# A change to a kernel

A Trainium2 kernel in raw Bass. Each change is traced through the code before it is run; then its result is given, and at the end why.

## The inputs

From the reference program:

~~~python
kernel_name = 'mk_gnn_resnorm_d1_gnn_r32_07c37c'
_drawn_inputs = setup_inputs
def setup_inputs(seed: int=0):
    np.random.seed(seed)
    _w = jnp.asarray
    def _rec_inputs():
        import jax
        import jax.numpy as jnp
        _gk = jax.random.key(seed)
        x = -0.000202 + 1 * jax.random.normal(jax.random.fold_in(_gk, 1), (50000, 128), jnp.float32)
        src = jax.random.randint(jax.random.fold_in(_gk, 2), (25000,), 0, 50000, jnp.int32)
        dst = jnp.minimum((50000 * jax.random.uniform(jax.random.fold_in(_gk, 3), (25000,)) ** 2.0).astype(jnp.int32), 49999)
        _o = jnp.argsort(dst, stable=True)
        src = src[_o]
        dst = dst[_o]
        return (x, src, dst)
    x, src, dst = _rec_inputs()
    def _L0_gnn_setup():
        import jax, jax.numpy as jnp
        import numpy as np
        N, E, D, H = (50000, 25000, 128, 4)
        DH = D // H
        BN_EPS = 1e-05
        key = jax.random.key(seed)
        ks = jax.random.split(key, 16)
        s = 0.02
        inp = {'x': jax.random.normal(ks[0], (N, D), dtype=jnp.float32), 'edge_index': jax.random.randint(ks[1], (2, E), 0, N, dtype=jnp.int64), 'Wk': jax.random.normal(ks[2], (D, D), dtype=jnp.float32) * s, 'bk': jnp.zeros((D,), jnp.float32), 'Wm': jax.random.normal(ks[3], (D, D), dtype=jnp.float32) * s, 'bm': jnp.zeros((D,), jnp.float32), 'Wq': jax.random.normal(ks[4], (D, D), dtype=jnp.float32) * s, 'bq': jnp.zeros((D,), jnp.float32), 'W1': jax.random.normal(ks[5], (D, D), dtype=jnp.float32) * s, 'b1': jnp.zeros((D,), jnp.float32), 'gamma': jnp.ones((D,), jnp.float32), 'beta': jnp.zeros((D,), jnp.float32), 'W2': jax.random.normal(ks[6], (D, D), dtype=jnp.float32) * s, 'b2': jnp.zeros((D,), jnp.float32)}
        return inp
    _L0_gnn_all = _L0_gnn_setup()
    _L0_gnn_in = {k: v for k, v in _L0_gnn_all.items() if k in ('Wk', 'bk', 'Wm', 'bm', 'Wq', 'bq', 'W1', 'b1', 'gamma', 'beta', 'W2', 'b2')}
    del _L0_gnn_all
    return {'x': x, 'src': src, 'dst': dst, 'L0_gnn_Wk': _L0_gnn_in['Wk'], 'L0_gnn_bk': _L0_gnn_in['bk'], 'L0_gnn_Wm': _L0_gnn_in['Wm'], 'L0_gnn_bm': _L0_gnn_in['bm'], 'L0_gnn_Wq': _L0_gnn_in['Wq'], 'L0_gnn_bq': _L0_gnn_in['bq'], 'L0_gnn_W1': _L0_gnn_in['W1'], 'L0_gnn_b1': _L0_gnn_in['b1'], 'L0_gnn_gamma': _L0_gnn_in['gamma'], 'L0_gnn_beta': _L0_gnn_in['beta'], 'L0_gnn_W2': _L0_gnn_in['W2'], 'L0_gnn_b2': _L0_gnn_in['b2']}
def setup_inputs(seed=0):
    import zlib
    import numpy as np
    out = dict(_drawn_inputs(seed))
    spreads = {'L0_gnn_bk': (0.0, 0.8),
     'L0_gnn_bm': (0.0, 0.1),
     'L0_gnn_bq': (0.0, 0.8),
     'L0_gnn_b1': (0.0, 0.8),
     'L0_gnn_gamma': (1.0, 0.547),
     'L0_gnn_beta': (0.0, 0.503),
     'L0_gnn_b2': (0.0, 0.1)}
    factors = {'L0_gnn_Wk': 8.0, 'L0_gnn_Wq': 8.0}
    for name, (base, spread) in spreads.items():
        noise = np.random.default_rng([zlib.crc32(name.encode()), seed]).standard_normal(out[name].shape)
        drawn = base * np.exp(spread * noise) if base else spread * noise
        out[name] = jnp.asarray(drawn.astype(out[name].dtype))
    for name, factor in factors.items():
        out[name] = (out[name] * factor).astype(out[name].dtype)
    return out
~~~

## The kernel

This version passes the check below. Parts that the changes do not touch are left out, as marked.

~~~python
import math
from contextlib import ExitStack
import concourse.bass as bass
from concourse import mybir
F32 = mybir.dt.float32
BF16 = mybir.dt.bfloat16
I32 = mybir.dt.int32
U16 = mybir.dt.uint16
ALU = mybir.AluOpType
ACT = mybir.ActivationFunctionType
AX = mybir.AxisListType
N = 50000
E = 25000
D = 128
H = 4
DH = D // H
EPS = 1e-5
P = 128
TILES = -(-E // P)
U = 7
GROUPS = TILES // U
GW = U * P
ROWS = TILES * P
SORT = 256
SR = TILES // 2
LP = E // SORT
CN = 14
CHUNK = P * CN
# ... lines 29 to 36 stand in the diff
EARLY = 19
PLACE = 17
SHADE = 24
EXTRA = {8: 24, 11: 25, 14: 26, 17: 27}
BLANK = 7
WIDE = SORT + P
ROOM = 8224
LOW = -1.0e30
SKIP = 100000
HALF = N // 2
assert CHUNKS == GROUPS
TAIL = 4
TURNS = [(min(c * CHUNK, N - CHUNK), CN) for c in range(CHUNKS - 1, 0, -1)] + [(P * TAIL, CN - TAIL), (0, TAIL)]
# ... lines 50 to 56 stand in the diff
    return sum(len(pieces(i)) for i in range(k))
def open_below(g):
    return min([TURNS[k][0] for k in range(DENSE_TURNS) if after(k) < GROUPS - 1 - g])
def build(nc, x, src, dst, Wk, bk, Wm, bm, Wq, bq, W1, b1, gamma, beta, W2, b2, y):
    ctx = ExitStack()
    with ctx:
        def sb(name, shape, dt=F32):
            return ctx.enter_context(nc.sbuf_tensor(name, shape, dt))
        def sem(name):
            return ctx.enter_context(nc.semaphore(name))
        z_d = nc.dram_tensor("z_d", [N, D], F32).ap()
        alpha_d = nc.dram_tensor("alpha_d", [ROWS, H], F32).ap()
        same_d = nc.dram_tensor("same_d", [P * SORT], BF16).ap()
        last_d = nc.dram_tensor("last_d", [P * SORT], BF16).ap()
        ident = sb("ident", [P, P])
# ... lines 72 to 74 left out
        sel = sb("sel", [3 * 32, GW], BF16)
# ... lines 76 to 86 left out
        big = sb("big", [P, ROWS])
# ... lines 88 to 92 left out
        rows = sb("rows", [P, 5, GW])
        ringA = sb("ringA", [P, 2, GW])
        ringB = sb("ringB", [P, 2, GW])
        zring = sb("zring", [P, 4, GW])
        flags = sb("flags", [P, 2, GW + 2], BF16)
        small = sb("small", [P, H])
        stage = sb("stage", [P, 2], I32)
        sc = sb("sc", [P, GROUPS * 32 + 4])
        gs = sb("gs", [P, H * TILES])
        sums = sb("sums", [P, 2, GROUPS])
# ... lines 103 to 109 left out
        lnst = sb("lnst", [P, 4, CN * 6])
        lnsm = sb("lnsm", [P, 4, 8, CN])
        rest_row = lnst[:, :, :].rearrange("p a n -> p (a n)")[0:1, 0:2 * D]
# ... lines 113 to 138 left out
        raw = area[:, 0:2 * SORT].bitcast(I32)
        turn = area[:, 2304:2304 + 5 * SORT].rearrange("p (k n) -> p k n", k=5)
        moved = area[:, 0:3 * WIDE].rearrange("p (a n) -> p a n", a=3)
        far = [area[:, (3 + i) * WIDE:(4 + i) * WIDE].bitcast(I32) for i in range(2)]
        going = area[:, 5 * WIDE:6 * WIDE].bitcast(I32)
        loose = area[:, 2304:2304 + 6 * SORT].rearrange("p (a n) -> p a n", a=6)
        seg, fwd, bwd = (area[:, i * (H + 1) * SORT:(i + 1) * (H + 1) * SORT] for i in range(3))
        both = room[:, 3 * (H + 1) * SORT:3 * (H + 1) * SORT + 4 * SORT]
        negs = key
        spots = t1[:, 0:4 * PT]
        xin = [room[:, i * CW:(i + 1) * CW] for i in range(4)]
        alpha_t = xin[3].bitcast(BF16)
        whole = sc[:, 0:GROUPS * 32].rearrange("p (g c) -> p g c", c=32)
        parts = xin[2][:, 0:3 * 16 * GROUPS].bitcast(BF16).rearrange("p (g a c) -> p g a c", a=3, c=32)
        late_flags = sc[:, :].bitcast(BF16)[:, 0:2 * (GW + 2)].rearrange("p (a n) -> p a n", a=2)
# ... lines 154 to 161 stand in the diff
        counted = sc[:, 2 * TILES:2 * TILES + 1]
        weight = gs[:, 0:2 * PT * H].rearrange("p (a t h) -> p a t h", a=2, h=H)
        score = gs[:, 2 * PT * H:4 * PT * H].rearrange("p (a h t) -> p a h t", a=2, h=H)
        PS = [ctx.enter_context(nc.psum_tensor(f"ps{i}", [P, 1024], F32)) for i in range(4)]
        turned_weights = [PS[n][0:96, 0:GW] for n in (0, 1, 3, 1)]
        first_z = [(PS[0][:, 512:512 + D], 0, 1), (PS[1][:, 0:3 * D], 1, 4), (PS[1][:, 512:512 + 3 * D], 4, U)]
        cells = [PS[2][:, 0:512], PS[2][:, 512:1024], PS[3][:, 0:512], PS[3][:, 512:1024]]
        pace = {n: sem(f"pace_{n}") for n in ("pool", "act", "dve", "pe")}
        lists_in, weights_in, biases_in = sem("lists_in"), sem("weights_in"), sem("biases_in")
        consts = sem("consts")
        consts2 = sem("consts2")
        raw_clear = sem("raw_clear")
        order_pe, order_dve = sem("order_pe"), sem("order_dve")
        dve_step, act_step, pool_step = sem("dve_step"), sem("act_step"), sem("pool_step")
        sorted_keys, shifted, marks, turned = sem("sorted_keys"), sem("shifted"), sem("marks"), sem("turned")
# ... lines 177 to 189 left out
        gen_ready, gen_in, gen_pe, gen_act, gen_dve, gen_done, gen_out = (
            sem(n) for n in ("gen_ready", "gen_in", "gen_pe", "gen_act", "gen_dve", "gen_done", "gen_out"))
        soft_pe, soft_dve, soft_act, soft_exp = (sem(n) for n in ("soft_pe", "soft_dve", "soft_act", "soft_exp"))
        weights_ready = sem("weights_ready")
        ones_made, ones_out = sem("ones_made"), sem("ones_out")
        a_out, a_all = sem("a_out"), sem("a_all")
        a_in = [sem(f"a_in{n}") for n in range(4)]
        f_in = [sem(f"f_in{h}") for h in range(4)]
        l_in = [sem(f"l_in{h}") for h in range(4)]
        ended_made, h_moved = sem("ended_made"), sem("h_moved")
        total_ready, total_made = sem("total_ready"), sem("total_made")
        rest_split = sem("rest_split")
        at_split, at_made, at_kept, spread, o_made = sem("at_split"), sem("at_made"), sem("at_kept"), sem("spread"), sem("o_made")
        run_sums = sem("run_sums")
        h_made, h_kept = sem("h_made"), sem("h_kept")
# ... lines 205 to 213 stand in the diff
        z_first = sem("z_first")
        e_relu, e_made, z_kept = sem("e_relu"), sem("e_made"), sem("z_kept")
        e_out = [sem(f"e_out{h}") for h in range(4)]
        def hold(eng, name, s, value):
            if isinstance(value, int):
                if value > 0:
                    eng.wait_ge(s, value)
            else:
                eng.wait_ge(s, value)
                eng.sem_inc(pace[name], 1)
        class Steps:
            def __init__(self, eng, name, s):
                self.eng, self.name, self.sem, self.n, self.local = eng, name, s, 0, 0
            def __call__(self, ins):
                ins.then_inc(self.sem, 1)
# ... lines 229 to 250 left out
        def group(t, g):
            return t[:, g * GW:(g + 1) * GW]
# ... lines 253 to 271 left out
        def split_weights(eng, step, whole, n):
            v, w = whole[:, n * U:(n + 1) * U, :], parts[:, n * U:(n + 1) * U, :, :]
# ... lines 274 to 284 left out
        def turn_nodes(t, k):
            first, n = TURNS[k]
            return t[first:first + P * n, :].rearrange("(p n) d -> p (n d)", p=P)
        block = ctx.enter_context(nc.Block())
        @block.sync
        def _(sp):
# ... lines 291 to 304 left out
            sp.dma_start(same_d.rearrange("(p n) -> p n", p=P), same16).then_inc(marks_out, 16)
            sp.dma_start(last_d.rearrange("(p n) -> p n", p=P), last16).then_inc(marks_out, 16)
            sp.wait_ge(marks_out, 32)
            def load_last(g):
                if g >= BLANK + 4:
                    sp.wait_ge(ended_made, g - 3 - BLANK)
                sp.dma_start(last[g % 4][:, :],
                             last_d[g * GW:g * GW + GW].partition_broadcast(P)).then_inc(l_in[g % 4], 16)
            def load_flags(g):
                if 4 <= g < BLANK + 4:
                    sp.wait_ge(h_kept, g - 3)
                if g >= BLANK + 4:
                    sp.wait_ge(run_sums, g - 3)
                sp.dma_start(flag[g % 4][:, 0:GW + 1],
                             same_d[g * GW:g * GW + GW + 1].partition_broadcast(P)).then_inc(f_in[g % 4], 16)
# ... lines 320 to 328 stand in the diff
                if c == CHUNKS - 1:
                    sp.wait_ge(zeroed, 16 * (CHUNKS - 1))
                sp.dma_start(nodes(z_d, c), zring[:, 0:2, :].rearrange("p a n -> p (a n)")).then_inc(zeroed, 16)
            sp.wait_ge(a_all, 1)
            for n in range(4):
                sp.dma_start(whole[:, n * U:(n + 1) * U, 0:U * H],
                             alpha_d.rearrange("(p g t) h -> p g (t h)", p=P, t=U)[:, n * U:(n + 1) * U, :])\
                  .then_inc(a_in[n], 16)
            sp.wait_ge(at_split, 1)
            sp.wait_ge(rest_split, 3)
            load_flags(2)
            load_flags(3)
            sp.wait_ge(at_made, 4)
            for g in range(BLANK, BLANK + 4):
                load_last(g)
            for g in range(4, GROUPS):
                load_flags(g)
                if g >= BLANK + 4:
                    load_last(g)
                if g in (14, 20):
                    load_x((g - 14) // 6)
            sp.wait_ge(spread, GROUPS)
# ... lines 351 to 376 stand in the diff
                    sp.wait_ge(e_out[h], 16 * U * (GROUPS // 4))
# ... lines 378 to 385 stand in the diff
            step = Steps(pool, "pool", pool_step)
            step(pool.memset(ident[:, :], 0.0))
            step(pool.memset(down[:, :], 0.0))
            step(pool.memset(up[:, :], 0.0))
            step(pool.memset(heads[:, :], 0.0))
            step(pool.memset(turn, 1.0))
            step(pool.memset(signs[:, :], 1.0))
            step(pool.memset(epsc[:, :], EPS))
            step(pool.iota(sign_i[:, 0:1], [[0, 1]], base=0, channel_multiplier=1))
            step.settle()
            for m, base in ((ident, 0), (down, 1), (up, -1)):
                step(pool.affine_select(out=m[:, :], in_=m[:, :], compare_op=ALU.not_equal, fill=1.0, base=base,
                                        pattern=[[-1, P]], channel_multiplier=1))
            step.settle()
            for h in range(H):
# ... lines 401 to 415 left out
            for g in range(GROUPS - 1):
                step(pool.memset(bound[:, g * U:(g + 1) * U], float(open_below(g))))
            step(pool.memset(bound[:, (GROUPS - 1) * U:TILES], float(N)))
            step(pool.memset(zring[:, 0:2, :], 0.0))
# ... lines 420 to 423 left out
            for q in range(3):
                own = sel[32 * q:32 * q + 32, :]
                step(pool.affine_select(out=own, in_=own, compare_op=ALU.is_ge, fill=0.0, base=0,
                                        pattern=[[1, GW]], channel_multiplier=-DH))
                step.settle()
                step(pool.affine_select(out=own, in_=own, compare_op=ALU.is_ge, fill=0.0, base=DH - 1,
                                        pattern=[[-1, GW]], channel_multiplier=DH))
# ... lines 431 to 434 left out
            def fetch(slot, table, t, done):
                for k in range(U):
                    pool.indirect_dma_start(out=rows[:, slot, k * D:(k + 1) * D], out_offset=None, in_=x[:, :],
                                            in_offset=column(table, t + k)).then_inc(done, 16)
            def fetch_messages(g):
# ... lines 440 to 444 left out
                fetch(slot_of(g), src_i, g * U, m_in[slot_of(g)])
# ... lines 446 to 451 left out
            with pool.If(many > 0):
                pool.wait_ge(gen_ready, 1)
                def pick(f):
# ... lines 455 to 457 left out
                    for a in range(2):
                        pool.indirect_dma_start(out=rows[:, 0, a * D:(a + 1) * D], out_offset=None, in_=x[:, :],
                                                in_offset=column(stage, a)).then_inc(gen_in, 16)
                step.loop(pool, 0, SORT, pick)
            step.n, step.local = before
            with pool.Else():
                for k in range(BLOCKS):
                    if k >= 2:
                        pool.wait_ge(p_turned, k - 1)
                    fetch(k % 2, pair_i[:, k % 3, :], (k // 3) * U, p_in[k % 2])
# ... lines 468 to 473 left out
            with pool.If(many > 0):
                def give(f):
# ... lines 476 to 480 left out
                    pool.indirect_dma_start(out=alpha_d[:, :], out_offset=column(stage, 0), in_=small[:, :],
                                            in_offset=None, bounds_check=ROWS - 2,
# ... lines 483 to 486 left out
            with pool.Else():
                for t in range(PT):
                    for a in range(2):
                        pool.indirect_dma_start(out=alpha_d[:, :], out_offset=column(back_i[:, a, :], t),
                                                in_=weight[:, a, t, :], in_offset=None, bounds_check=ROWS - 2,
# ... lines 492 to 499 left out
            for g in range(SHADE, GROUPS - 1):
                fetch_messages(g)
            left = GROUPS - 1
            pool.wait_ge(m_turned, slot_before(left) + 1)
            pool.wait_ge(zeroed, 16 * CHUNKS)
            for g in range(BLANK, GROUPS):
                pool.wait_ge(run_sums, g + 1)
                pool.wait_ge(l_in[g % 4], ((g - BLANK) // 4 + 1) * 16)
                if g >= BLANK + 2:
                    pool.wait_ge(h_made, g - 1)
                pool.tensor_tensor(ended[:, g % 2, :], ringB[:, g % 2, :], last[g % 4][:, :],
                                   ALU.mult).then_inc(ended_made, 1)
                k = g - BLANK
                if k < U:
                    pool.indirect_dma_start(out=rows[:, slot_of(left), k * D:(k + 1) * D], out_offset=None, in_=x[:, :],
                                            in_offset=column(src_i, left * U + k)).then_inc(m_in[slot_of(left)], 16)
            pool.wait_ge(zeroed, 16 * CHUNKS)
            for s in range(GROUPS):
                if s:
                    pool.wait_ge(z_kept, s)
                for k in range(U):
# ... lines 521 to 527 stand in the diff
            act.wait_ge(biases_in, 16 * 7)
            act.wait_ge(consts2, 1)
            def messages(g):
                p = g % 2
                act.wait_ge(m_turned, g + 1)
                if g >= 2:
                    act.wait_ge(m_made, g - 1)
                act.activation(ringA[:, p, :], PS[2 * p][:, 0:GW], ACT.Identity).then_inc(mx_kept, 1)
                act.dma_start(nodes(z_d, g), zring[:, 0:2, :].rearrange("p a n -> p (a n)")).then_inc(zeroed, 16)
                act.wait_ge(m_made, g + 1)
                act.activation(group(big, g), PS[2 * p + 1][:, 0:GW], ACT.Identity,
                               bias=bmc[:, 0:1]).then_inc(m_kept, 1)
            def extra_turned(g, at):
                act.wait_ge(m_turned, g + 1)
                act.activation(ringA[:, 0, :], PS[2 * (1 - at % 2) + 1][:, 0:GW], ACT.Identity).then_inc(mx_kept, 1)
            def extra_made(g, at):
                act.wait_ge(m_made, g + 1)
                act.activation(group(big, g), PS[2 * (1 - at % 2) + 1][:, 0:GW], ACT.Identity,
# ... lines 546 to 550 left out
            with act.If(many > 0):
                with act.Fori(0, SORT) as f:
                    hold(act, "act", gen_pe, 3 * f + 1)
                    act.activation(ringA[:, 0, 0:2 * D], PS[0][:, 0:2 * D], ACT.Identity).then_inc(gen_act, 1)
                act.wait_ge(soft_act, 1)
                act.activation(both[:, 0:H * SORT], both[:, 0:H * SORT], ACT.Exp).then_inc(soft_exp, 1)
            with act.Else():
                for k in range(BLOCKS):
# ... lines 559 to 562 left out
                    act.activation(ringA[:, p, :], PS[2 * p][:, 0:GW], ACT.Identity).then_inc(px_kept, 1)
                    if is_query(k):
# ... lines 565 to 568 left out
                        act.activation(zring[:, 2 + j % 2, :], PS[2 * p + 1][:, 0:GW], ACT.Identity,
# ... lines 570 to 575 left out
            def square(g):
                if g >= 2:
                    act.wait_ge(squares, g - 1)
                if g < BLANK:
                    act.wait_ge(h_kept, g + 1)
                    act.activation(zring[:, 2 + g % 2, :], group(big, g), ACT.Square,
                                   accum_out=sums[:, 1, g:g + 1]).then_inc(squares, 1)
                    return
                h = PS[2 * (g % 2) + 1][:, 0:GW]
                act.wait_ge(h_made, g + 1)
                act.activation(zring[:, 2 + g % 2, :], h, ACT.Square,
                               accum_out=sums[:, 1, g:g + 1]).then_inc(squares, 1)
                act.activation(group(big, g), h, ACT.Identity).then_inc(h_moved, 1)
            for n in range(4):
                act.wait_ge(at_made, n + 1)
                act.activation(alpha_t[0:96, n * GW:(n + 1) * GW], turned_weights[n], ACT.Identity)\
                   .then_inc(at_kept, 1)
            for g in range(GROUPS - 2):
# ... lines 594 to 598 left out
            late = act.value_load(late_i[0:1, 0:1], min_val=0, max_val=ROWS)
            def settle():
                square(GROUPS - 2)
                square(GROUPS - 1)
                act.wait_ge(bn_var, 1)
                act.activation(bn[:, 3:4], bn[:, 2:3], ACT.Sqrt, bias=epsc[:, 0:1]).then_inc(bn_sd, 1)
                act.wait_ge(bn_bias, 1)
                act.activation(bn[:, 8:9], bn[:, 7:8], ACT.Relu).then_inc(bn_rest, 1)
                act.wait_ge(zeroed, 16 * CHUNKS)
            def relu(s):
                if s >= 2:
                    act.wait_ge(e_made, s + 1)
                h = group(big, GROUPS - 1 - s)
                for a, b in ((0, D), (D, GW)) if s == 0 else ((0, GW),):
                    act.activation(ringA[:, s % 2, a:b], h[:, a:b], ACT.Relu, bias=bn[:, 7:8],
# ... lines 614 to 622 stand in the diff
                act.activation(lnsm[:, s % 4, 4, 0:n], lnsm[:, s % 4, 3, 0:n], ACT.Sqrt, scale=1.0 / D,
                               bias=epsc[:, 0:1]).then_inc(l_sd, 1)
            def normalise(s):
# ... lines 626 to 654 stand in the diff
            def two(view, w):
                return view.rearrange("p (n two s) -> p n two s", two=2, s=w)
            def exchange(a, b, w):
                ia, ib = two(a, w), two(b, w)
                step.settle()
                step(dve.tensor_tensor(ib[:, :, 0, :], ia[:, :, 0, :], ia[:, :, 1, :], ALU.min))
                step(dve.tensor_tensor(ib[:, :, 1, :], ia[:, :, 0, :], ia[:, :, 1, :], ALU.max))
                return b, a
            def mirror(a, b, w):
                ia, ib = two(a, w), two(b, w)
                step.settle()
                step(dve.tensor_tensor(ib[:, :, 0, :], ia[:, :, 0, :], ia[:, :, 1, ::-1], ALU.min))
                step(dve.tensor_tensor(ib[:, :, 1, :], ia[:, :, 0, ::-1], ia[:, :, 1, :], ALU.max))
                return b, a
            def sign(a, b, col):
# ... lines 670 to 769 left out
            step(dve.tensor_copy(identb[:, :], ident[:, :]))
# ... lines 771 to 830 left out
            step(dve.tensor_reduce(counted, ends[:, 0:TILES - U], AX.X, ALU.add))
# ... lines 832 to 1081 left out
            with dve.If(many > 0):
# ... lines 1083 to 1095 left out
                def take(f):
                    hold(dve, "dve", gen_pe, 3 * f + 2)
                    step(dve.tensor_scalar(ringB[:, 0, 0:D], PS[1][:, D:2 * D], bkc[:, 0:1], None, ALU.add))
                    step.settle()
                    dve.scalar_tensor_tensor(ringB[:, 0, D:2 * D], PS[1][:, 0:D], bqc[:, 0:1], ringB[:, 0, 0:D],
# ... lines 1101 to 1110 left out
            with dve.Else():
# ... lines 1112 to 1122 left out
                def scored(n):
# ... lines 1124 to 1126 left out
                    dve.tensor_copy(score[:, n % 2, :, j * U:(j + 1) * U],
                                    PS[2 * (b % 2) + 1][:, GW:GW + U * H].rearrange("p (t h) -> p h t", h=H))\
# ... lines 1129 to 1131 left out
                for n in range(2 * PG):
# ... lines 1133 to 1137 left out
                    dve.scalar_tensor_tensor(ringB[:, n % 2, :], PS[2 * (b % 2) + 1][:, 0:GW], bkc[:, 0:1],
                                             zring[:, 2 + (n // 2) % 2, :], ALU.add, ALU.mult).then_inc(qk_made, 1)
# ... lines 1140 to 1147 left out
            def weigh(g):
                out = PS[2 * (g % 2)][:, 0:GW]
                dve.wait_ge(spread, g + 1)
                dve.wait_ge(m_kept, g + 1)
                n = min(GW, E - g * GW)
                dve.scalar_tensor_tensor(out[:, 0:n], group(big, g)[:, 0:n], 1.0, out[:, 0:n], ALU.mult, ALU.mult,
                                         accum_out=sums[:, 0, g:g + 1]).then_inc(o_made, 1)
            def scan(g):
# ... lines 1156 to 1160 left out
                if 2 <= g < BLANK + 2:
                    dve.wait_ge(h_made, g - 1)
                if g >= BLANK + 2:
                    dve.wait_ge(ended_made, g - 1 - BLANK)
                dve.tensor_tensor_scan(ringB[:, r, :], flag[g % 4][:, 0:GW], PS[2 * r][:, 0:GW],
                                       ringB[:, 1 - r, GW - 1:GW] if g else 0.0,
                                       ALU.mult, ALU.add).then_inc(run_sums, 1)
            def keep(g):
                dve.wait_ge(h_made, g + 1)
                dve.scalar_tensor_tensor(group(big, g), flag[g % 4][:, 1:GW + 1], 0.0, PS[2 * (g % 2) + 1][:, 0:GW],
                                         ALU.is_equal, ALU.mult).then_inc(h_kept, 1)
            for i in range(GROUPS):
# ... lines 1173 to 1178 left out
            dve.wait_ge(o_made, GROUPS)
# ... lines 1180 to 1188 left out
            dve.wait_ge(squares, GROUPS)
            step(dve.tensor_reduce(bn[:, 1:2], sums[:, 1, :], AX.X, ALU.add))
            step.settle()
            step(dve.scalar_tensor_tensor(bn[:, 2:3], bn[:, 1:2], 1.0 / N, bn[:, 4:5], ALU.mult, ALU.add))
            step.settle()
            dve.sem_inc(bn_var, 1)
            dve.wait_ge(bn_sd, 1)
            step(dve.reciprocal(bn[:, 4:5], bn[:, 3:4]))
            step(dve.tensor_tensor(bn[:, 6:7], b1c[:, 0:1], bn[:, 6:7], ALU.subtract))
            step.settle()
            step(dve.tensor_tensor(bn[:, 5:6], bn[:, 4:5], gammac[:, 0:1], ALU.mult))
            step.settle()
            step(dve.scalar_tensor_tensor(bn[:, 7:8], bn[:, 6:7], bn[:, 5:6], betac[:, 0:1], ALU.mult, ALU.add))
            step.settle()
            dve.sem_inc(bn_bias, 1)
            dve.wait_ge(rest_made, 1)
            step(dve.tensor_copy(restw[:, :], PS[0][:, 0:D]))
            step.settle()
# ... lines 1207 to 1213 stand in the diff
            first_edges(0)
            step(dve.tensor_scalar(rest_row[:, 0:D], restw[0:1, :], -1.0, None, ALU.mult))
            step(dve.tensor_tensor(rest_row[:, D:2 * D], restw[0:1, :], b2r[0:1, :], ALU.add))
            step.settle()
            high16 = spare16[0:1, 0:2 * D]
            step(dve.tensor_copy(high16, rest_row))
            step.settle()
            step(dve.tensor_tensor(rest_row, rest_row, high16, ALU.subtract))
            step.settle()
            step(dve.tensor_copy(middle16, rest_row))
            step.settle()
            step(dve.tensor_tensor(low16, rest_row, middle16, ALU.subtract))
            step(dve.tensor_copy(spare16[32:33, 0:2 * D], middle16))
            step.settle()
            step(dve.tensor_copy(spare16[64:65, 0:2 * D], low16))
            step.settle()
            dve.sem_inc(rest_ready, 1)
            first_edges(1)
            first_edges(2)
# ... lines 1233 to 1242 stand in the diff
                if some:
                    step.settle()
                    step(dve.tensor_tensor(q[:, 0, :], st[:, :, 1], st[:, :, 4], ALU.add))
                    step(dve.tensor_tensor(q[:, 1, :], st[:, :, 1], st[:, :, 4], ALU.subtract))
                    step(dve.tensor_tensor(q[:, 2, :], st[:, :, 2], st[:, :, 5], ALU.add))
                    step.settle()
                    step(dve.tensor_tensor(q[:, 1, :], q[:, 1, :], q[:, 1, :], ALU.mult))
                    step.settle()
                    dve.scalar_tensor_tensor(q[:, 3, :], q[:, 1, :], D / 4.0, q[:, 2, :],
# ... lines 1252 to 1258 stand in the diff
                    dve.wait_ge(z_moved, i + 1)
                    dve.tensor_tensor(xin[h][:, a:b], xin[h][:, a:b], cells[i % 4][:, 0:b - a],
                                      ALU.add).then_inc(z_used, 1)
                if going_:
                    add(0)
                if some:
                    if s > 4:
                        dve.wait_ge(d_done, s - 4)
                    dve.wait_ge(l_sd, s)
                    step(dve.reciprocal(q[:, 5, :], q[:, 4, :]))
                    step.settle()
                    dve.scalar_tensor_tensor(q[:, 6, :], q[:, 0, :], -0.5, q[:, 5, :],
                                             ALU.mult, ALU.mult).then_inc(l_scale, 1)
                if going_:
# ... lines 1273 to 1279 stand in the diff
                dense_turn(s)
            step.settle()
        @block.tensor
        def _(pe):
            pe.wait_ge(consts, 1)
            def wide(out, w, data):
                pe.matmul(out[:, 0:512], w[:, :], data[:, 0:512], start=True, stop=True)
                return pe.matmul(out[:, 512:GW], w[:, :], data[:, 512:GW], start=True, stop=True)
            def flip(out, data):
                for k in range(U):
                    last = pe.transpose(out[:, k * P:(k + 1) * P], data[:, k * P:(k + 1) * P], ident[:, :])
                return last
            pe.wait_ge(order_pe, 1)
            pe.matmul(PS[0][:, 0:1], down[:, :], t2[:, SORT - 1:SORT], start=True, stop=True).then_inc(order_dve, 1)
            pe.wait_ge(order_pe, 2)
# ... lines 1295 to 1300 left out
            for m, t in enumerate((key, pay, t1)):
                for c in range(2):
                    last = pe.transpose(PS[m][:, c * P:(c + 1) * P], t[:, c * P:(c + 1) * P], ident[:, :])
# ... lines 1304 to 1309 left out
            def messages(g):
                p = g % 2
                pe.wait_ge(m_in[slot_of(g)], turn_in_slot(g) * 16 * U)
# ... lines 1313 to 1315 left out
                flip(PS[2 * p], rows[:, slot_of(g), :]).then_inc(m_turned, 1)
# ... lines 1317 to 1329 left out
            pe.transpose(PS[1][0:PT, 0:P], spots[:, 3 * PT:4 * PT], ident[:, :])
            pe.transpose(PS[1][0:PT, P:2 * P], spots[:, 2 * PT:3 * PT], ident[:, :]).then_inc(placed_pe, 1)
# ... lines 1332 to 1338 left out
            def cross(R, n, back):
                asked[0] += 1
                pe.wait_ge(soft_pe, asked[0])
                pe.transpose(PS[3][0:n, 0:R], pack[0:R, 0:n], ident[0:R, 0:R])
                pe.transpose(PS[3][0:n, P:P + R], pack[0:R, H:H + n], ident[0:R, 0:R]).then_inc(soft_dve, 1)
# ... lines 1344 to 1346 left out
                pe.transpose(PS[3][0:R, 512:512 + n], cscan[0:n, at:at + R], ident[0:n, 0:n]).then_inc(soft_dve, 1)
            with pe.If(many > 0):
                with pe.Fori(0, SORT) as f:
                    hold(pe, "pe", gen_in, 32 * f + 32)
                    pe.transpose(PS[0][:, 0:D], rows[:, 0, 0:D], ident[:, :])
                    pe.transpose(PS[0][:, D:2 * D], rows[:, 0, D:2 * D], ident[:, :]).then_inc(gen_pe, 1)
# ... lines 1353 to 1357 left out
                    pe.matmul(PS[2][:, 0:H], ringB[:, 0, D:2 * D], heads[:, :], start=True, stop=True)\
# ... lines 1359 to 1366 left out
            with pe.Else():
# ... lines 1368 to 1370 left out
                def score_heads(n):
# ... lines 1372 to 1375 left out
                    for k in range(U):
                        last = pe.matmul(PS[2 * (b % 2) + 1][:, GW + k * H:GW + (k + 1) * H],
                                         ringB[:, n % 2, k * P:(k + 1) * P], heads[:, :], start=True, stop=True)
                    last.then_inc(s_made, 1)
                for k in range(BLOCKS):
                    p = k % 2
                    pe.wait_ge(p_in[p], 16 * U * (k // 2 + 1))
                    if k >= 2:
                        pe.wait_ge(px_kept, k - 1)
                    flip(PS[2 * p], rows[:, p, :]).then_inc(p_turned, 1)
# ... lines 1386 to 1397 left out
                for a in range(2):
                    for h in range(H):
                        last = pe.transpose(PS[0][0:PT, (a * H + h) * P:(a * H + h + 1) * P], score[:, a, h, :],
                                            ident[:, :])
# ... lines 1402 to 1405 left out
                for a in range(2):
                    for h in range(H):
                        at = (a * H + h) * P
                        last = pe.transpose(PS[a][:, h * P:h * P + PT], both[0:PT, at:at + P], ident[0:PT, 0:PT])
# ... lines 1410 to 1413 left out
            def expand(g):
                p = g % 2
                pe.wait_ge(at_kept, g // U + 1)
                if g >= 2:
                    pe.wait_ge(run_sums, g - 1)
                for k in range(U):
# ... lines 1420 to 1422 left out
            def first_layer(g):
# ... lines 1424 to 1431 left out
                wide(PS[2 * p + 1], w1, ringB[:, p, :] if g < BLANK else ended[:, p, :]).then_inc(h_made, 1)
            def turn_weights(n):
# ... lines 1434 to 1439 left out
                for g in range(n * U, (n + 1) * U):
                    last = pe.matmul(turned_weights[n][:, (g - n * U) * P:(g - n * U + 1) * P],
# ... lines 1442 to 1444 left out
            def extra_turn(g, at):
                pe.wait_ge(m_in[slot_of(g)], turn_in_slot(g) * 16 * U)
                pe.wait_ge(m_made, g)
                kept_h(pe, at)
                flip(PS[2 * (1 - at % 2) + 1], rows[:, slot_of(g), :]).then_inc(m_turned, 1)
# ... lines 1450 to 1460 left out
            for i in range(GROUPS):
                if i + 2 < GROUPS:
# ... lines 1463 to 1471 left out
            def rests():
                pe.wait_ge(bn_rest, 1)
                pe.wait_ge(run_sums, GROUPS)
                pe.matmul(PS[0][:, 0:D], bn[:, 8:9].to_broadcast([P, P]), w2[:, :], start=True, stop=True)\
                  .then_inc(rest_made, 1)
            def first_edges():
                pe.wait_ge(squares, GROUPS)
# ... lines 1479 to 1484 left out
            def edges(s):
                pe.wait_ge(e_relu, s + 2)
                if s == 1:
                    pe.wait_ge(rest_ready, 1)
                    pe.wait_ge(z_first, len(first_z))
                if s >= 3:
                    pe.wait_ge(z_kept, s - 2)
                out = PS[s % 2]
                for a, b in ((0, 4), (4, U)):
                    pe.matmul(out[:, a * D:b * D].rearrange("p (n d) -> p n d", d=D), ones16,
                              less.unsqueeze(1).to_broadcast([96, b - a, D]), start=True, stop=False)
                    for k in range(a, b):
                        last = pe.matmul(out[:, k * D:(k + 1) * D], ringA[:, s % 2, k * P:(k + 1) * P], w2[:, :],
                                         start=False, stop=k == b - 1)
                last.then_inc(e_made, 1)
            def move(s):
                for j, (a, b) in enumerate(pieces(s)):
                    i = pieces_to(s) + j
                    if i >= 4:
                        pe.wait_ge(z_used, i - 3)
# ... lines 1505 to 1512 stand in the diff
                first_edges()
                for s in range(1, GROUPS):
                    edges(s)
                for s in range(DENSE_TURNS):
                    move(s)
# ... lines 1518 to 1528 stand in the diff
    import numpy as np
    import concourse.bacc as bacc
    from concourse.bass_utils import run_bass_kernel_spmd as run
    nc = bacc.Bacc("TRN2", target_bir_lowering=False, num_devices=1)
    arrays, args = {}, []
    for name in _NAMES:
        a = np.ascontiguousarray(inputs[name])
        arrays[f"in_{name}"] = a
        args.append(nc.dram_tensor(f"in_{name}", a.shape, mybir.dt.from_np(a.dtype), kind="ExternalInput").ap())
    y = nc.dram_tensor("y", (N, D), F32, kind="ExternalOutput").ap()
    build(nc, *args, y)
    return run(nc, [arrays], core_ids=[0]).results[0]["y"]
~~~

## The check

Each version is built for the chip and then run in the instruction-level simulator with its race detector on. The run must end, and the outputs must be finite and agree with the reference within bounds. A version can fail by a data race, a semaphore race, a deadlock, NaN or inf, wrong values, a read of memory that it has not written, or a refusal by the build. The simulator fills memory that was never written with NaN and refuses most reads of bytes that still belong to an earlier tile.

## Change 1, to the kernel above

~~~diff
--- before.py
+++ after.py
@@ -29,8 +29,7 @@
 CHUNKS = -(-N // CHUNK)
 OVER = CHUNKS * CHUNK - N
 CW = CN * D
-LAG = 2
-BEHIND = 3
+LEAD = 4
 PT = 42
 PG = PT // U
 BLOCKS = 3 * PG
@@ -50,7 +49,7 @@
 DENSE_TURNS = len(TURNS)
 FIRST = [0, 1, 4]
 def after(k):
-    return GROUPS - DENSE_TURNS + k if k >= DENSE_TURNS - 1 else min(k - k // 9 + k // 27, GROUPS - 1)
+    return k - min(k // 3, 4) + (2 if k == DENSE_TURNS - 2 else 3 if k == DENSE_TURNS - 1 else 0)
 def pieces(k):
     return [(a, min(a + 512, TURNS[k][1] * D)) for a in range(0, TURNS[k][1] * D, 512)]
 def pieces_to(k):
@@ -154,8 +153,9 @@
         flag = [flags[:, 0], flags[:, 1], late_flags[:, 0], late_flags[:, 1]]
         last = [xin[2][:, a * GW // 2:(a + 1) * GW // 2].bitcast(BF16) for a in (1, 2, 0, 3)]
         ended = zring[:, 0:2, :]
-        zin = [rows[:, 0:2, :].rearrange("p a n -> p (a n)"), rows[:, 2:4, :].rearrange("p a n -> p (a n)"),
-               ringB[:, :, :].rearrange("p a n -> p (a n)")]
+        pair = lambda t, a: t[:, a:a + 2, :].rearrange("p a n -> p (a n)")
+        zin = [pair(rows, 0), pair(rows, 2), pair(ringB, 0), pair(zring, 2)]
+        xin.append(pair(zring, 0))
         full_i = zring[:, 2, 0:3 * SORT].bitcast(I32).rearrange("p (n a) -> p n a", a=3)
         bound = sc[:, 0:TILES]
         ends = sc[:, TILES:2 * TILES]
@@ -205,9 +205,9 @@
         squares = sem("squares")
         bn_var, bn_sd, bn_bias, bn_rest = sem("bn_var"), sem("bn_sd"), sem("bn_bias"), sem("bn_rest")
         rest_made, rest_ready = sem("rest_made"), sem("rest_ready")
-        x_in = [sem(f"x_in{i}") for i in range(4)]
-        z_in = [sem(f"z_in{i}") for i in range(3)]
-        d_out = [sem(f"d_out{i}") for i in range(4)]
+        x_in = [sem(f"x_in{i}") for i in range(5)]
+        z_in = [sem(f"z_in{i}") for i in range(4)]
+        d_out = [sem(f"d_out{i}") for i in range(5)]
         l_var, l_sd, l_scale = (sem(f"l_{n}") for n in ("var", "sd", "scale"))
         z_moved, z_used = sem("z_moved"), sem("z_used")
         d_done = sem("d_done")
@@ -320,9 +320,9 @@
             load_flags(0)
             load_flags(1)
             def load_x(s):
-                if s >= 4:
-                    sp.wait_ge(d_out[s % 4], (s // 4) * 16)
-                sp.dma_start(xin[s % 4][:, 0:TURNS[s][1] * D], turn_nodes(x, s)).then_inc(x_in[s % 4], 16)
+                if s >= 5:
+                    sp.wait_ge(d_out[s % 5], (s // 5) * 16)
+                sp.dma_start(xin[s % 5][:, 0:TURNS[s][1] * D], turn_nodes(x, s)).then_inc(x_in[s % 5], 16)
             sp.wait_ge(consts2, 1)
             sp.wait_ge(weights_ready, 1)
             for c in range(SHADE, CHUNKS):
@@ -351,26 +351,21 @@
             load_x(3)
             sp.wait_ge(ended_made, GROUPS - BLANK)
             load_x(2)
+            sp.wait_ge(h_made, GROUPS)
+            load_x(4)
+            sp.wait_ge(squares, GROUPS)
             sp.wait_ge(late_ready, 1)
             late = sp.value_load(late_i[0:1, 0:1], min_val=0, max_val=ROWS)
             def load_z(s, last):
                 for b in range(max(0, last - 3), last + 1):
                     sp.wait_ge(e_out[b % 4], (b // 4 + 1) * 16 * U)
-                if s >= 3:
-                    sp.wait_ge(z_moved, pieces_to(s - 2))
-                sp.dma_start(zin[s % 3][:, 0:TURNS[s][1] * D], turn_nodes(z_d, s)).then_inc(z_in[s % 3], 16)
-            def store(s):
-                sp.wait_ge(d_done, s + 1)
-                if s == 1:
-                    sp.wait_ge(d_out[0], 16)
-                sp.dma_start(turn_nodes(y, s), xin[s % 4][:, 0:TURNS[s][1] * D]).then_inc(d_out[s % 4], 16)
+                if s >= 4:
+                    sp.wait_ge(z_moved, pieces_to(s - 3))
+                sp.dma_start(zin[s % 4][:, 0:TURNS[s][1] * D], turn_nodes(z_d, s)).then_inc(z_in[s % 4], 16)
             def work(together):
-                for s in range(DENSE_TURNS + LAG):
-                    if s < DENSE_TURNS:
-                        load_z(s, after(s) if together else GROUPS - 1)
-                    if s >= LAG:
-                        store(s - LAG)
-                    if 4 <= s + 1 < DENSE_TURNS:
+                for s in range(DENSE_TURNS):
+                    load_z(s, after(s) if together else GROUPS - 1)
+                    if 5 <= s + 1 < DENSE_TURNS:
                         load_x(s + 1)
             with sp.If(late > 0):
                 for h in range(4):
@@ -378,8 +373,9 @@
                 work(False)
             with sp.Else():
                 work(True)
+            for h in range(5):
+                sp.wait_ge(d_out[h], 16 * len(range(h, DENSE_TURNS, 5)))
             for h in range(4):
-                sp.wait_ge(d_out[h], 16 * len(range(h, DENSE_TURNS, 4)))
                 sp.wait_ge(e_out[h], 16 * U * (GROUPS // 4))
         @block.gpsimd
         def _(pool):
@@ -521,7 +517,7 @@
                     if s == 0 and k in FIRST:
                         pool.wait_ge(z_first, FIRST.index(k) + 1)
                     pool.indirect_dma_start(out=z_d[:, :], out_offset=column(out_i, (GROUPS - 1 - s) * U + k),
-                                            in_=zring[:, s % 4, k * D:(k + 1) * D], in_offset=None,
+                                            in_=group(big, GROUPS - 1 - s)[:, k * D:(k + 1) * D], in_offset=None,
                                             bounds_check=N - 1, oob_is_err=False).then_inc(e_out[s % 4], 16)
         @block.scalar
         def _(act):
@@ -614,9 +610,7 @@
                                    scale=bn[:, 5:6]).then_inc(e_relu, 1)
             def keep_edges(s):
                 act.wait_ge(e_made, s + 3)
-                if s >= 4:
-                    act.wait_ge(e_out[s % 4], (s // 4) * 16 * U)
-                act.activation(zring[:, s % 4, :], PS[s % 2][:, 0:GW], ACT.Identity).then_inc(z_kept, 1)
+                act.activation(group(big, GROUPS - 1 - s), PS[s % 2][:, 0:GW], ACT.Identity).then_inc(z_kept, 1)
             def root(s):
                 n = TURNS[s][1]
                 act.wait_ge(l_var, s + 1)
@@ -626,29 +620,34 @@
                 p = s % 4
                 act.wait_ge(l_scale, s + 1)
                 for j in range(TURNS[s][1]):
-                    row = xin[p][:, j * D:(j + 1) * D]
+                    row = xin[s % 5][:, j * D:(j + 1) * D]
                     ins = act.activation(row, row, ACT.Identity, bias=lnsm[:, p, 6, j:j + 1],
                                          scale=lnsm[:, p, 5, j:j + 1])
                 ins.then_inc(d_done, 1)
-            def work(edge, dense):
-                if edge:
-                    relu(0)
-                for s in range(DENSE_TURNS + BEHIND + 1):
-                    k = s - BEHIND - 1
-                    if edge and s + 1 < GROUPS:
-                        relu(s + 1)
-                    if edge and 1 <= s < GROUPS:
-                        keep_edges(s)
-                    if dense and 0 <= k < DENSE_TURNS:
-                        root(k)
-                        normalise(k)
+                act.wait_ge(d_done, s + 1)
+                if s == 1:
+                    act.wait_ge(d_out[0], 16)
+                act.dma_start(turn_nodes(y, s), xin[s % 5][:, 0:TURNS[s][1] * D]).then_inc(d_out[s % 5], 16)
+            def edge(s):
+                if s + 1 < GROUPS:
+                    relu(s + 1)
+                if 1 <= s < GROUPS:
+                    keep_edges(s)
+            def work(together):
+                relu(0)
+                for s in range(LEAD if together else GROUPS):
+                    edge(s)
+                for k in range(DENSE_TURNS):
+                    root(k)
+                    if together:
+                        edge(k + LEAD)
+                    normalise(k)
             with act.If(late > 0):
                 settle()
-                work(True, False)
-                work(False, True)
+                work(False)
             with act.Else():
                 settle()
-                work(True, True)
+                work(True)
         @block.vector
         def _(dve):
             step = Steps(dve, "dve", dve_step)
@@ -1207,7 +1206,7 @@
             def first_edges(j):
                 out, a, b = first_z[j]
                 dve.wait_ge(e_made, j + 1)
-                dve.tensor_tensor(zring[:, 0, a * D:b * D].rearrange("p (n d) -> p n d", d=D),
+                dve.tensor_tensor(group(big, GROUPS - 1)[:, a * D:b * D].rearrange("p (n d) -> p n d", d=D),
                                   out.rearrange("p (n d) -> p n d", d=D),
                                   restw[:, :].unsqueeze(1).to_broadcast([P, b - a, D]),
                                   ALU.subtract).then_inc(z_first, 1)
@@ -1233,10 +1232,10 @@
             late = dve.value_load(late_i[0:1, 0:1], min_val=0, max_val=ROWS)
             def bn_rows(p, a, b):
                 for j in range(a, b):
-                    step(dve.bn_stats(lnst[:, p, 6 * j:6 * j + 6], xin[p][:, j * D:(j + 1) * D]))
+                    step(dve.bn_stats(lnst[:, p % 4, 6 * j:6 * j + 6], xin[p % 5][:, j * D:(j + 1) * D]))
             def dense_turn(s):
                 going_, some = s < DENSE_TURNS, s > 0
-                h, p = s % 4, (s - 1) % 4
+                h, p = s % 5, (s - 1) % 4
                 m = TURNS[s - 1][1] if some else 0
                 q = lnsm[:, p, :, 0:m]
                 st = lnst[:, p, 0:6 * m].rearrange("p (n s) -> p n s", s=6)
@@ -1252,7 +1251,7 @@
                                              ALU.mult, ALU.add).then_inc(l_var, 1)
                 if going_:
                     n = TURNS[s][1]
-                    dve.wait_ge(x_in[h], (s // 4 + 1) * 16)
+                    dve.wait_ge(x_in[h], (s // 5 + 1) * 16)
                 def add(j):
                     a, b = pieces(s)[j]
                     i = pieces_to(s) + j
@@ -1273,7 +1272,7 @@
                     for j in range(1, len(pieces(s))):
                         add(j)
                     dve.wait_ge(z_used, pieces_to(s + 1))
-                    bn_rows(h, 0, n)
+                    bn_rows(s, 0, n)
             with dve.If(late > 0):
                 dve.wait_ge(e_out[(GROUPS - 1) % 4], 16 * U * (GROUPS // 4))
             for s in range(DENSE_TURNS + 1):
@@ -1505,8 +1504,8 @@
                     pe.matmul(cells[i % 4][:, 0:b - a].rearrange("p (n d) -> p n d", d=D), ones16,
                               more.unsqueeze(1).to_broadcast([96, (b - a) // D, D]), start=True, stop=False)
                     if j == 0:
-                        pe.wait_ge(z_in[s % 3], (s // 3 + 1) * 16)
-                    pe.matmul(cells[i % 4][:, 0:b - a], ident[:, :], zin[s % 3][:, a:b], start=False,
+                        pe.wait_ge(z_in[s % 4], (s // 4 + 1) * 16)
+                    pe.matmul(cells[i % 4][:, 0:b - a], ident[:, :], zin[s % 4][:, a:b], start=False,
                               stop=True).then_inc(z_moved, 1)
             with pe.If(late > 0):
                 rests()
@@ -1518,11 +1517,12 @@
             with pe.Else():
                 rests()
                 first_edges()
-                for s in range(1, DENSE_TURNS + BEHIND):
-                    if s < GROUPS:
-                        edges(s)
-                    if s >= BEHIND:
-                        move(s - BEHIND)
+                for s in range(1, LEAD + 1):
+                    edges(s)
+                for k in range(DENSE_TURNS):
+                    move(k)
+                    if k + LEAD + 1 < GROUPS:
+                        edges(k + LEAD + 1)
 _NAMES = ["x", "src", "dst", "L0_gnn_Wk", "L0_gnn_bk", "L0_gnn_Wm", "L0_gnn_bm", "L0_gnn_Wq", "L0_gnn_bq",
           "L0_gnn_W1", "L0_gnn_b1", "L0_gnn_gamma", "L0_gnn_beta", "L0_gnn_W2", "L0_gnn_b2"]
 def kernel(**inputs):
~~~

### Trace

1. The hunks in order.
- Constants: `LAG`, `BEHIND` go; `LEAD = 4` comes.
- `after(k)`: new schedule, which also feeds `open_below`, `bound` and so `late`.
- Views: `zin` grows to 4 (adds zring 2:4) and `xin` to 5 (adds zring 0:2).
- Semaphores: `x_in`, `d_out` become 5; `z_in` becomes 4.
- SP: `load_x` modulo 5, `load_x(4)` after `h_made`, a `squares` wait, `load_z` modulo 4, stores removed, final waits redone.
- Pool: the scatter source moves from zring to `group(big, ...)`.
- ACT: `keep_edges` writes `big` and loses its `e_out` wait; `normalise` now issues the store; `work` is reordered.
- DVE: `first_edges` writes `big`; indices become modulo 5 and modulo 4.
- PE: `z_in` modulo 4, and `edges`/`move` are interleaved anew.

2. Sizes. TILES=196, GROUPS=28, GW=896, CHUNK=1792, CHUNKS=28, DENSE_TURNS=29. `pair(zring, 2)` has 2*896=1792 columns, equal to CW. No allocation grows. `after` gives 0,1,2,2,3,4,4,5,6,6,7,8,8 for k=0..12, then k-4 up to after(26)=22, then after(27)=25 and after(28)=27.

3. Is the schedule consistent with the bounds? `open_below(26)` takes the turns with after(k)<1, only turn 0, giving 48208. `open_below(27)` would be an empty min, but the loop stops at `range(GROUPS - 1)` and the last group is set to N. The data are about 50000*u^2. Turn 13 needs about 8.2 groups and 10 are waited for (0..9). Turn 26 needs 22.7, with 0..22 waited. Turn 27 needs 25.2, with 0..25 waited. `late` is probably 0, so the Else path runs.

4. Can the new xin[4] overwrite live bytes? zring 0:2 last held `ended`, written by Pool and read by PE `first_layer`. SP waits `ended_made` 21, then `h_made` 28, before `load_x(4)`. The zeroing DMAs also read these bytes, but Pool waits `zeroed` 16*CHUNKS before it writes `ended`, so those reads precede. The printed waits order this load.

5. zin[3] is zring 2:4, the scratch output of `square`. `sp.wait_ge(squares, GROUPS)` stands before every `load_z`. Reuse: load_z(4) waits `z_moved` pieces_to(1), the last move of turn 0 out of zin[0]; load_z(7) waits pieces_to(4), the last move of turn 3. That matches four slots.

6. Does writing `big` destroy h before it is read? `relu(s)` reads group 27-s and raises `e_relu` to s+2. `edges(s)` waits s+2, raises `e_made` to s+3, and `keep_edges(s)` waits s+3. For s=0, DVE writes piece j after `e_made` j+1. The wait of `first_edges` on `e_relu` is in left-out lines 1479-1484, and is not judged. Each group is written once, so no SBUF slot needs the removed `e_out` wait.

7. Deadlock check, first trips. ACT: relu(0), relu(1), relu(2)+keep(1), relu(3)+keep(2), relu(4)+keep(3). PE: edges(1..4), move(0). edges(4) waits e_relu 6, given by relu(4), and z_kept 2. move(0) waits z_in[0], which needs e_out of group 0 from `z_first`. DVE adds, and dense_turn(1) raises l_var to 1. root(0) then runs, followed by relu(5) (e_made 6 = edges(3)) and keep(4) (e_made 7 = edges(4), issued before move(0)). PE edges(5) gets relu(5).
Middle: load_z(12) needs scatter 8; keep(8) follows root(4). load_x(13) waits for store 8, from normalise(8), which needs dense_turn(9), already loaded.
Last: keep(27) comes at k=23, and load_z(28) needs scatter 27. No cycle appears.

8. Stores. `normalise` waits `d_done` s+1 before its DMA, so the DMA does not depend on ACT queue order. Turn 1 overlaps turn 0 in rows 48208..48383, and `act.wait_ge(d_out[0], 16)` separates them. load_x(5) waits d_out[0] 16. Final totals: turns 0,5,..25 give 6, up to h=3 (3..28) with 6, and h=4 with 5. `x_in` reuse is ordered behind `d_out`, and `z_in` reuse behind `z_moved`.

9. lnst uses `p % 4` on write and (s-1)%4 on read; lnsm is modulo 4 on both engines, with DVE waiting d_done s-4 before rewriting row 6. xin is modulo 5 in DVE, ACT and SP. These agree.

10. The removed wait `act.wait_ge(e_out[s % 4], (s // 4) * 16 * U)` had a second effect: z_kept s, and so scatter s on Pool, could only follow full completion of scatter s-4 on the same semaphore. Is that order still present? Pool waits only `z_kept` s. For s=7 it comes from keep_edges(7) in edge(7), k=3, after root(3). root(3) needs turn 3's load, and load_z(3) waited only for groups up to after(3)=2. Nothing there waits for scatter 3. load_z(4), which waits for group 3, is not a predecessor of root(3): `l_var` 4 is raised in dense_turn(4) before add(0) of turn 4.

11. So scatter 3 and scatter 7 can both be in flight on e_out[3], seven DMAs each. SP in load_z(4) executes `sp.wait_ge(e_out[3], 112)`. The Trainium skill (DMA: Bandwidth & Descriptors) says a DMA's 16 increments come from engines that finish independently, and that two in-flight DMAs sharing one semaphore let the later one's early increments fill the earlier one's count. Nor does one Pool queue order them, as nothing orders the 16 engines among themselves.

12. Steady state: load_z(k), k>=12, waits for group k-4 at a threshold on e_out[k%4]. Scatter k adds to the same semaphore once keep_edges(k) has run, after root(k-4), which implies only scatters up to after(k-4)=k-8. Scatter k-4 is therefore uncovered and the wait is ambiguous in every such turn. Does k=4 escape? Scatter 4 needs root(0), and load_z(0) waited for group 0, so the first pair is ordered; the fault starts when `after` lags, at group 3. The `late` path waits only for totals, so it is unaffected. If the wait passes early, the load of z_d may also miss scatter rows, a data consequence of the same fault.

13. Weighing. Buffers, slot counts and engine order close on printed waits. The open place is the sharing of `e_out[s % 4]` between groups s and s+4 after the removal in `keep_edges`. It rests on ordering rather than values: in simulated timing scatter 3 would usually have finished, so wrong values and deadlock are less likely. A detector that judges waits by which increments can meet them would meet this first. The remaining doubt is whether it takes increments from one Pool queue as ordered. The forecast is a semaphore race at `load_z`'s wait on `e_out`.

Verdict before the run: it fails with a semaphore race (chance of passing: 30 in 100).

### Result

The version failed with a semaphore race.

~~~text
SemaphoreRace: Pool (I-2387) increments semaphore 223:e_out3 from 112 to 128 and is not ordered after SP (I-441)'s wait for it >= 112, which can be met by Pool (I-2299) (incremented it to 16), Pool (I-2302) (incremented it to 32), Pool (I-2305) (incremented it to 48), Pool (I-2308) (incremented it to 64), Pool (I-2311) (incremented it to 80), Pool (I-2314) (incremented it to 96), Pool (I-2317) (incremented it to 112) and also by Pool (I-2302) (incremented it to 32), Pool (I-2305) (incremented it to 48), Pool (I-2308) (incremented it to 64), Pool (I-2311) (incremented it to 80), Pool (I-2314) (incremented it to 96), Pool (I-2317) (incremented it to 112) and this update: on hardware the wait may pass after either.
~~~

## Trying a fix

Steps 10 and 11 found this: the message's 112 to 128 on `e_out3` is group 7's first scatter, and SP's wait for 112 counts group 3. A repair must order each scatter after the one four groups earlier; Pool's loop covers every pair without restoring ACT's stall.

~~~diff
--- before.py
+++ after.py
@@ -514,4 +514,6 @@
                 if s:
                     pool.wait_ge(z_kept, s)
+                if s >= 4:
+                    pool.wait_ge(e_out[s % 4], (s // 4) * 16 * U)
                 for k in range(U):
                     if s == 0 and k in FIRST:
~~~

Before scatter 7, Pool now waits for all 112 increments of group 3, so the uncounted increments follow the counted ones; every later pair follows alike. The new wait needs only scatters that Pool issued earlier, so it closes no cycle, and the totals stay 784. The remaining risk is a second fault behind this one, perhaps in left-out lines or in the z_d rows that a turn reads; the printed waits and the row estimates leave little room for it. Chance of passing: 86 in 100.

The patched version passed the check.

The pass confirms that ordering each scatter after the one four groups earlier closes the race; it does not prove the patch on a chip, where the patched version was not run. The try's "A repair must order each scatter after the one four groups earlier" is too strict: increments that a wait does not count are also safe when they are ordered after that wait, and a semaphore of their own would end the sharing. The patch cures the fault. It gives up the overlap of scatters s and s-4 in flight, but leaves ACT free of the removed wait. Restoring that wait in `keep_edges` is another place to mend.

## Why change 1 failed

The rule is from the Trainium skill (DMA: Bandwidth & Descriptors): DMAs in flight on one semaphore can fill each other's count. The removed wait of `keep_edges` guarded the zring slot and, through `z_kept`, also kept Pool from issuing a scatter before the one four groups earlier had landed. A chip could be harmed too: turn 26 needs group 22, whose wait scatter 26 can help to meet (not run).

The trace in hindsight. Steps 10 and 11 decided it. Step 12 is false in part. It calls the wait ambiguous "in every such turn", but there is no scatter 28, so turn 28 is not such a case. It says root(k-4) implies "after(k-4)=k-8", but for k = 12 to 15 `after(k-4)` is 6, 6, 7, 8, not 4 to 7; group k-4 stays uncovered all the same. The first result settles the doubt in step 13: one Pool queue does not order these increments. Step 6 left the wait of `first_edges` on `e_relu` in left-out lines.

To carry over. When a change removes a wait for DMA completions, here that of a ring slot, check whether that wait also ordered two DMA batches on one semaphore. For each remaining wait that counts only the first batch, the second batch's increments must still be ordered after that wait or after the increments that it counts.
